# A change to a kernel

A Trainium2 kernel in raw Bass. Each change is traced through the code before it is run; then its result is given, and at the end why.

## The inputs

From the reference program:

~~~python
kernel_name = 'mk_conv_seq_d2_conv_nchw512_r2_c64233'
~~~

The reference program's inputs, by name, type and shape:

~~~text
x: float32 [8, 256, 48, 48]
L0_conv_Wk: float32 [256, 256]
L0_conv_bk: float32 [256]
L0_conv_Wq: float32 [256, 256]
L0_conv_bq: float32 [256]
L0_conv_Wv: float32 [256, 256]
L0_conv_bv: float32 [256]
L0_conv_Wp: float32 [256, 256]
L0_conv_bp: float32 [256]
L1_conv_w_qkv: float32 [768, 256]
L1_conv_w_dw: float32 [768, 1, 5, 5]
L1_conv_w_pw: float32 [96, 8, 8]
L1_conv_w_proj: float32 [256, 512]
L1_conv_bn_gamma: float32 [256]
L1_conv_bn_beta: float32 [256]
~~~

## The kernel

This version passes the check below. Parts that the changes do not touch are left out, as marked.

~~~python
from contextlib import ExitStack
import concourse.bass as bass
from concourse import mybir
from concourse.alu_op_type import AluOpType as ALU
ACT = mybir.ActivationFunctionType
F32 = mybir.dt.float32
F32R = mybir.dt.float32r
AX = mybir.AxisListType
P = 128
NIMG, C, H, W = 8, 256, 48, 48
HW = H * W
CT = C // P
CHUNK = 8 * W
NCH = HW // CHUNK
HEADS0, HD0 = 8, 32
PAIR = 2 * P
NPAIR = HW // PAIR
DIM, SCALE5 = 8, 5
NU = 6
PARTS = (1, 2, 1, 2, 0, 0)
HALVES = (0, 0, 1, 1, 0, 1)
EPS_ATT, EPS_BN = 1e-15, 1e-5
NG = 8
PY, PX = H // 2, W // 4
PLANE = PY * PX
ROW = PX + 1
PADDED = (PY + 1) * ROW
COLUMNS = (2, 3, 0, 1)
NB = 16
HB = NB // 2
KROWS = 3
OUTS = DIM * NG
WINDOW = PY * ROW
DT, AG = -(-NG * PADDED // P), HW // (2 * P)
DG = -(-DT // 2)
QPAD = DT * P
PRODUCTS = ((0, 0, 0), (0, 1, 0), (2, 0, 1), (2, 1, 1))
SEG = (0, None, DG, 2 * DG)
NTR = 2 * DG
SPIN = HW // 2
SPINS = [[lane // 16 * 16 + 2 * k + lane % 2 for lane in range(32)] for k in range(DIM)]
def slot_of(product):
    _, source, half = PRODUCTS[product]
    return 2 * source + half
def wait_count(eng, sem, value):
    if isinstance(value, int) and value <= 0:
        return
    eng.wait_ge(sem, value)
def settle(eng, value):
    return value if isinstance(value, int) else eng.snap(value)
def image_of(array, i):
    return array[i] if isinstance(i, int) else array[bass.ds(i, 1)].rearrange("o p c t -> p (o c) t")
def cut(array, *shapes):
    pieces, first = [], 0
    for shape in shapes:
        size = 1
        for n in shape:
            size *= n
        names = "abc"[:len(shape)]
        pieces.append(array[:, first:first + size].rearrange(
            f"p ({' '.join(names)}) -> p {' '.join(names)}", **{k: n for k, n in zip(names, shape)}))
        first += size
    return pieces
def phase_l0(nc, dram, sem):
    with ExitStack() as ctx:
        def sb(name, shape, dtype=F32):
            return ctx.enter_context(nc.sbuf_tensor(name, shape, dtype))
        def ps(name, shape):
            return ctx.enter_context(nc.psum_tensor(name, shape, F32))
        xs = sb("xs", [P, 2, CT, HW])
        xhi = sb("xhi", [P, 2, CT, HW], F32R)
        xlo = sb("xlo", [P, 2, CT, HW], F32R)
        wkqv = sb("wkqv", [P, CT, 3 * C])
        whi = sb("whi", [P, CT, 3 * C], F32R)
        wlo = sb("wlo", [P, CT, 3 * C], F32R)
        wp = sb("wp", [P, CT, C])
        bqv = sb("bqv", [P, 2, C])
        bkp = sb("bkp", [P, 2, CT])
        ident = sb("ident0", [P, P])
        mask32 = sb("mask32", [P, P])
        keys = sb("keys", [P, CT, HW])
        nmax = sb("nmax", [P, CT])
        ksum = sb("ksum", [P, CT])
        rk = sb("rk", [P, CT])
        vT = sb("vT", [P, HW // P, C])
        ekT = sb("ekT", [P, 2, 2, C])
        ctxm = sb("ctxm", [P, CT, P])
        qs = sb("qs", [P, NPAIR, 2, HEADS0, HD0])
        qmx = sb("qmx", [P, 2, 2 * HEADS0])
        qsm = sb("qsm", [P, 2, 2 * HEADS0])
        qrc = sb("qrc", [P, 2, 2 * HEADS0])
        mthi = sb("mthi", [P, CT, C], F32R)
        mtlo = sb("mtlo", [P, CT, C], F32R)
        qnhi = sb("qnhi", [P, 2, CT, PAIR], F32R)
        qnlo = sb("qnlo", [P, 2, CT, PAIR], F32R)
        kx = ps("kx", [P, 2, 512])
        qv = ps("qv", [P, 4, 512])
        ep = ps("ep", [P, 2, 512])
        def ebank(n):
            return ep[:, n % 2, :].rearrange("p (t c) -> p t c", t=2)
        (w_in, wkqv_in, w_hi, w_lo, x_in0, x_in1, x_out0, x_out1, hi_ready, lo_ready, k_filled, k_freed, nmax_ready, exp_done,
         qv_filled, v_done, q_added, e_filled, e_freed, ctx_step, ctx_masked, rk_ready, m_filled, mthi_ready, mtlo_ready, qnlo_ready, q_maxed,
         q_shifted, q_exp, q_summed, q_recip, q_ready, x_filled, x1_done) = (
            sem(f"l0_{n}") for n in (
                "w_in wkqv_in w_hi w_lo x_in0 x_in1 x_out0 x_out1 hi_ready lo_ready k_filled k_freed nmax_ready exp_done "
                "qv_filled v_done q_added e_filled e_freed ctx_step ctx_masked rk_ready m_filled mthi_ready mtlo_ready qnlo_ready q_maxed "
                "q_shifted q_exp q_summed q_recip q_ready x_filled x1_done").split())
        x_in, x_out = (x_in0, x_in1), (x_out0, x_out1)
        NW = 5
        NE = 2 * NPAIR
        NK = CT * NCH
        PIECES = 4
        PIECE = HW // PIECES
        x_first = [sem(f"l0_x_first{s}") for s in range(PIECES)]
        def piece(array, par, s):
            return array[:, par, :, s * PIECE:(s + 1) * PIECE]
        def split_input(eng, par, it):
            eng.wait_ge(x_in[1 - par], (it + 1) * 16)
            return 1 - par
        block = ctx.enter_context(nc.Block())
        @block.sync
        def _(sp):
            sp.dma_start(wkqv[:], dram["wkqv"]).then_inc(wkqv_in, 16)
            for s in range(PIECES):
                sp.dma_start(piece(xs, 0, s), dram["x"][0][:, :, s * PIECE:(s + 1) * PIECE]).then_inc(x_first[s], 16)
            for dst, name in ((wp, "wp"), (bqv, "bqv"), (bkp, "bkp"), (ident, "ident"), (mask32, "mask32")):
                sp.dma_start(dst[:], dram[name]).then_inc(w_in, 16)
            sp.dma_start(xs[:, 1], dram["x"][1]).then_inc(x_in[1], 16)
            for it in range(0, NIMG // 2 - 1):
                for par in range(2):
                    written = settle(sp, (2 * it + par + 1) * NPAIR)
                    stored = settle(sp, (it + 1) * 16)
                    here = settle(sp, 2 * it + par)
                    there = settle(sp, 2 * it + par + 2)
                    sp.wait_ge(x1_done, written)
                    sp.dma_start(image_of(dram["x1"], here),
                                 xs[:, par]).then_inc(x_out[par], 16)
                    sp.wait_ge(x_out[par], stored)
                    sp.dma_start(xs[:, par], image_of(dram["x"], there)).then_inc(x_in[par], 16)
            for par in range(2):
                n = NIMG - 2 + par
                sp.wait_ge(x1_done, (n + 1) * NPAIR)
                sp.dma_start(dram["x1"][n], xs[:, par]).then_inc(x_out[par], 16)
            for par in range(2):
# ... lines 145 to 151 stand in the diff
                (lhi, llo), (rhi, rlo) = left, right
                nc.tensor.matmul(out, lhi, rhi, start=start, stop=False, skip_group_check=True)
                nc.tensor.matmul(out, lhi, rlo, start=False, stop=False, skip_group_check=True)
                return nc.tensor.matmul(out, llo, rhi, start=False, stop=stop, skip_group_check=True)
            def image(n, par):
                def x_part(kc, first, size):
                    return tuple(x[:, par, kc, first:first + size] for x in (xhi, xlo))
                def w_part(kc, first, size):
# ... lines 160 to 165 stand in the diff
                        pe.wait_ge(k_freed, n * NK + g - 1)
                    for kc in range(CT):
                        mm = product3(kx[:, (g + 1) % 2, :CHUNK], w_part(kc, m * P, P), x_part(kc, c * CHUNK, CHUNK),
                                      kc == 0, kc == CT - 1)
                    mm.then_inc(k_filled, 1)
                def token_major(g):
                    wait_count(pe, v_done, n * NPAIR + g - 1)
                    wait_count(pe, q_added, n * NPAIR + g - 1)
                    for t in range(2):
                        for kc in range(CT):
                            mm = product3(qv[:, 2 * (g % 2) + t, :], x_part(kc, (2 * g + t) * P, P),
                                          w_part(kc, C, 2 * C), kc == 0, kc == CT - 1)
                    mm.then_inc(qv_filled, 1)
                def turn_keys(g):
                    if g == 0:
                        pe.wait_ge(exp_done, (n + 1) * CT)
                    wait_count(pe, e_freed, n * NE + g - 1)
                    if g < 2:
                        wait_count(pe, qnlo_ready, n * NPAIR)
                    for t in range(2):
                        for h in range(CT):
                            mm = nc.tensor.transpose(ebank(g)[:, t, h * P:(h + 1) * P],
                                                     keys[:, h, (2 * g + t) * P:(2 * g + t + 1) * P], ident[:])
                    mm.then_inc(e_filled, 1)
                def context(g):
                    pe.wait_ge(e_freed, n * NE + g + 1)
                    pe.wait_ge(v_done, n * NPAIR + g + 1)
                    if g == 0:
                        pe.wait_ge(k_freed, (n + 1) * NK)
                    for t in range(2):
                        for h in range(CT):
                            mm = nc.tensor.matmul(kx[:, 0, h * P:(h + 1) * P],
                                                  vT[:, 2 * g + t, h * P:(h + 1) * P],
                                                  ekT[:, g % 2, t, h * P:(h + 1) * P],
                                                  start=(g == 0 and t == 0 and h == 0),
                                                  stop=(g == NPAIR - 1 and t == 1), skip_group_check=True)
                    mm.then_inc(ctx_step, 1)
                def turn_queries(g):
                    k = NPAIR + g
                    pe.wait_ge(q_ready, n * NPAIR + g + 1)
                    pe.wait_ge(e_freed, n * NE + k - 1)
                    if g >= 2:
                        pe.wait_ge(qnlo_ready, n * NPAIR + g - 1)
                    for t in range(2):
                        for h in range(CT):
                            src = qs[:, g, t, 4 * h:4 * h + 4, :].rearrange("p a b -> p (a b)")
                            mm = nc.tensor.transpose(ebank(k)[:, h, t * P:(t + 1) * P], src, ident[:])
                    mm.then_inc(e_filled, 1)
# ... lines 214 to 234 stand in the diff
                        turn_keys(g - 2)
                    if g >= 3:
                        context(g - 3)
                for g in range(NPAIR - 2, NPAIR):
                    turn_keys(g)
                    context(g - 1)
                turn_queries(0)
                context(NPAIR - 1)
                turn_queries(1)
                pe.wait_ge(ctx_masked, n + 1)
                for h in range(CT):
                    mm = nc.tensor.matmul(kx[:, 1, h * C:(h + 1) * C], ctxm[:, h], wp[:, h],
# ... lines 247 to 254 stand in the diff
            for it in range(1, NIMG // 2):
                for par in range(2):
                    image(2 * it + par, par)
        @block.scalar
        def _(act):
            act.wait_ge(wkqv_in, 16)
            nc.scalar.copy(whi[:], wkqv[:]).then_inc(w_hi, 1)
            def high(par, s):
                nc.scalar.copy(piece(xhi, par, s), piece(xs, par, s)).then_inc(hi_ready, 1)
            for s in range(PIECES):
                act.wait_ge(x_first[s], 16)
                high(0, s)
            act.wait_ge(w_in, 16 * NW)
            def image(n, par, it, nxt):
                def exponentials(g):
                    act.wait_ge(e_filled, n * NE + g + 1)
                    wait_count(act, ctx_step, n * NPAIR + g - 1)
                    nc.scalar.copy(ekT[:, g % 2], ebank(g)).then_inc(e_freed, 1)
                def exp_q(g):
                    act.wait_ge(q_shifted, n * NPAIR + g + 1)
                    nc.scalar.activation(qs[:, g], qs[:, g], ACT.Exp).then_inc(q_exp, 1)
                wait_count(act, e_filled, n * NE)
                for g in range(NK):
                    m, c = g // NCH, g % NCH
                    act.wait_ge(k_filled, n * NK + g + 1)
                    nc.scalar.activation(keys[:, m, c * CHUNK:(c + 1) * CHUNK], kx[:, (g + 1) % 2, :CHUNK],
                                         ACT.Identity, bias=bkp[:, 0, m:m + 1]).then_inc(k_freed, 1)
                wait_count(act, rk_ready, n)
                for m in range(CT):
                    act.wait_ge(nmax_ready, n * CT + m + 1)
                    nc.scalar.activation(keys[:, m, :], keys[:, m, :], ACT.Exp, bias=nmax[:, m:m + 1],
                                         accum_out=ksum[:, m:m + 1]).then_inc(exp_done, 1)
                for g in range(NPAIR):
# ... lines 288 to 297 stand in the diff
                    act.wait_ge(e_filled, n * NE + NPAIR + g + 1)
                    wait_count(act, x_filled, n * NPAIR + (g - 1 if g >= 2 else 0))
                    nc.scalar.copy(qnhi[:, g % 2], ebank(NPAIR + g)).then_inc(e_freed, 1)
                for g in range(2):
                    queries(g)
                act.wait_ge(m_filled, n + 1)
                act.wait_ge(rk_ready, n + 1)
                wait_count(act, mtlo_ready, n * CT)
                wait_count(act, x_filled, n * NPAIR)
                for h in range(CT):
                    nc.scalar.activation(mthi[:, h], kx[:, 1, h * C:(h + 1) * C], ACT.Copy, scale=rk[:, h:h + 1]
                                         ).then_inc(mthi_ready, 1)
                for g in range(2, NPAIR):
                    queries(g)
            for par in range(2):
                image(par, par, 0, True)
            for it in range(1, NIMG // 2 - 1):
                for par in range(2):
                    image(2 * it + par, par, it, True)
            for par in range(2):
                image(NIMG - 2 + par, par, NIMG // 2 - 1, par == 0)
        @block.gpsimd
        def _(pool):
            def low(n, par, s):
# ... lines 322 to 329 stand in the diff
                    qh = qs[:, g].rearrange("p t h d -> p (t h) d")
                    nc.gpsimd.tensor_tensor(qh, qh, qrc[:, g % 2].rearrange("p (h o) -> p h o", o=1).to_broadcast(
                        [P, 2 * HEADS0, HD0]), ALU.mult).then_inc(q_ready, 1)
                if nxt:
                    for s in range(PIECES):
                        low(n + 1, 1 - par, s)
            for par in range(2):
                image(par, par, True)
            for it in range(1, NIMG // 2 - 1):
                for par in range(2):
                    image(2 * it + par, par, True)
            for par in range(2):
                image(NIMG - 2 + par, par, par == 0)
        @block.vector
# ... lines 344 to 349 stand in the diff
                    dve.wait_ge(qv_filled, n * NPAIR + g + 1)
                    if g == 0:
                        wait_count(dve, ctx_step, n * NPAIR)
                    nc.vector.tensor_tensor(vT[:, 2 * g:2 * g + 2, :], qv[:, 2 * (g % 2):2 * (g % 2) + 2, C:2 * C],
                                            bqv[:, 1:2, :].to_broadcast([P, 2, C]), ALU.add).then_inc(v_done, 1)
                def shift_q(g):
                    if g == 0:
                        wait_count(dve, e_filled, n * NE)
                    q = qs[:, g].rearrange("p t h d -> p t (h d)")
                    qh = qs[:, g].rearrange("p t h d -> p (t h) d")
                    nc.vector.tensor_tensor(q, qv[:, 2 * (g % 2):2 * (g % 2) + 2, 0:C],
                                            bqv[:, 0:1, :].to_broadcast([P, 2, C]), ALU.add).then_inc(q_added, 1)
                    dve.wait_ge(q_added, n * NPAIR + g + 1)
                    nc.vector.tensor_reduce(qmx[:, g % 2], qh, AX.X, ALU.max).then_inc(q_maxed, 1)
                    dve.wait_ge(q_maxed, n * NPAIR + g + 1)
                    nc.vector.tensor_tensor(qh, qh, qmx[:, g % 2].rearrange("p (h o) -> p h o", o=1).to_broadcast(
                        [P, 2 * HEADS0, HD0]), ALU.subtract).then_inc(q_shifted, 1)
                def sum_q(g):
                    qh = qs[:, g].rearrange("p t h d -> p (t h) d")
                    dve.wait_ge(q_exp, n * NPAIR + g + 1)
                    nc.vector.tensor_reduce(qsm[:, g % 2], qh, AX.X, ALU.add).then_inc(q_summed, 1)
                    dve.wait_ge(q_summed, n * NPAIR + g + 1)
                    wait_count(dve, q_ready, n * NPAIR + g - 1)
                    nc.vector.reciprocal(qrc[:, g % 2], qsm[:, g % 2]).then_inc(q_recip, 1)
                def low_q(g):
                    dve.wait_ge(e_freed, n * NE + NPAIR + g + 1)
                    wait_count(dve, x_filled, n * NPAIR + (g - 1 if g >= 2 else 0))
                    nc.vector.tensor_tensor(qnlo[:, g % 2], ebank(NPAIR + g), qnhi[:, g % 2].bitcast(F32),
                                            ALU.subtract).then_inc(qnlo_ready, 1)
                def add_x(g):
                    dve.wait_ge(x_filled, n * NPAIR + g + 1)
                    for m in range(CT):
                        xt = xs[:, par, m, g * PAIR:(g + 1) * PAIR]
                        last = nc.vector.scalar_tensor_tensor(out=xt, in0=kx[:, g % 2, m * PAIR:(m + 1) * PAIR],
                                                              scalar=bkp[:, 1, m:m + 1], in1=xt,
                                                              op0=ALU.add, op1=ALU.add)
                    last.then_inc(x1_done, 1)
                wait_count(dve, exp_done, n * CT)
                for m in range(CT):
                    dve.wait_ge(k_freed, n * NK + (m + 1) * NCH)
                    nc.vector.tensor_reduce(nmax[:, m:m + 1], keys[:, m, :], AX.X, ALU.max,
                                            negate=True).then_inc(nmax_ready, 1)
                for g in range(NPAIR):
                    values(g)
                    shift_q(g)
                    if g >= 1:
                        sum_q(g - 1)
                sum_q(NPAIR - 1)
                dve.wait_ge(exp_done, (n + 1) * CT)
                wait_count(dve, mthi_ready, n * CT)
                wait_count(dve, mtlo_ready, n * CT)
                nc.vector.reciprocal(rk[:], ksum[:]).then_inc(rk_ready, 1)
                dve.wait_ge(ctx_step, (n + 1) * NPAIR)
                nc.vector.tensor_tensor(ctxm[:], kx[:, 0, 0:CT * P].rearrange("p (h k) -> p h k", h=CT),
                                        mask32[:].rearrange("p (o k) -> p o k", o=1).to_broadcast([P, CT, P]),
                                        ALU.mult).then_inc(ctx_masked, 1)
# ... lines 406 to 413 stand in the diff
                for g in range(NPAIR):
                    if 1 <= g < NPAIR - 1:
                        low_q(g + 1)
                    add_x(g)
            for par in range(2):
                image(par, par)
            for it in range(1, NIMG // 2):
                for par in range(2):
                    image(2 * it + par, par)
def phase_l1(nc, dram, sem, bnst, q, x1, work, early):
    with ExitStack() as ctx:
        def sb(name, shape, dtype=F32):
            return ctx.enter_context(nc.sbuf_tensor(name, shape, dtype))
        def ps(name, shape):
            return ctx.enter_context(nc.psum_tensor(name, shape, F32))
        wqkv = sb("wqkv", [P, CT, NU, P])
        wproj = sb("wproj", [P, 4, C])
        taps = sb("taps", [P, 2, NB, DIM + KROWS * NG])
        wc = sb("wc", [P, NB, KROWS, DIM, NG])
        ident = sb("ident1", [P, P])
        mask8 = sb("mask8", [P, 2, P])
        headsel = sb("headsel", [P, 2, 2, 32])
        spread = sb("spread", [P, 2, 4, P], F32R)
        qpad, rep, kva, stage, vkraw = cut(work, (2, QPAD), (2, NB * PADDED + ROW), (2, HW), (2, HB // 2, PLANE), (2, P + 1))
        rcp = work[:, 5 * CT * HW:5 * CT * HW + 2 * CHUNK]
        kvT = sb("kvT", [P, 2, 2, 2, P + 1])
        vkm = sb("vkm", [P, 2, P])
        vkmT = sb("vkmT", [P, 2, P])
        dsel = sb("dsel", [P, 4, 2, 32])
        mt = sb("mt1", [P, 4, C])
        rhi = sb("rhi", [P, 2, CHUNK], F32R)
        rlo = sb("rlo", [P, 2, CHUNK], F32R)
        spun = sb("spun", [P, 2, SPIN])
        sums = sb("sums", [P, 2, DIM])
        vkd = sb("vkd", [P, 2, DIM + 1])
        pj = ps("pj", [P, 2, 512])
        cv = ps("cv", [P, 2, 512])
        tr = ps("tr", [P, 2, 512])
        vk = ps("vk", [P, 512])
        ao = ps("ao", [P, 512])
        (w_in, w_first, taps_in0, taps_in1, x_in, zeroed, ones_set, wc_ready, pj_filled, pj_freed, rep_in0, rep_in1,
         padded_out0, padded_out1, cv_filled, cv_freed, lay_stored0, lay_stored1, lay_stored2, lay_stored3, lay_done0, lay_done1, lay_done2, lay_done3, spun_ready, spun_summed, vkd_ready, tr_filled, tr_freed, vk_step, vk_freed,
         vkm_ready, dsel_ready, sa_filled, sa_freed, sb_filled, sb_freed, den_filled, den_freed, r_ready,
         bc_filled, bc_freed, q_copied, rhi_ready, rlo_ready, spread_ready, y_filled, y_freed, bn_done, y_out) = (
            sem(f"l1_{n}") for n in (
                "w_in w_first taps_in0 taps_in1 x_in zeroed ones_set wc_ready pj_filled pj_freed rep_in0 rep_in1 "
                "padded_out0 padded_out1 cv_filled cv_freed lay_stored0 lay_stored1 lay_stored2 lay_stored3 lay_done0 lay_done1 lay_done2 lay_done3 spun_ready spun_summed vkd_ready tr_filled tr_freed vk_step vk_freed "
                "vkm_ready dsel_ready sa_filled sa_freed sb_filled sb_freed den_filled den_freed r_ready "
                "bc_filled bc_freed q_copied rhi_ready rlo_ready spread_ready y_filled y_freed bn_done y_out").split())
        taps_in = (taps_in0, taps_in1)
        rep_in, padded_out = (rep_in0, rep_in1), (padded_out0, padded_out1)
        lay_stored, lay_done = ((lay_stored0, lay_stored1), (lay_stored2, lay_stored3)), ((lay_done0, lay_done1), (lay_done2, lay_done3))
        NFIRST, NW = 1, 5
        last_image = NIMG - 1
        NDEN = NCH // 2
        NREP, NLAY = 16, 16
        Y_CHUNKS = {1: (0, 1), 2: (2, 3), 3: (4, 5)}
        SPREADS = {(0, 5): range(0, 2), (0, 6): range(2, 5), (0, 7): range(5, 8),
                   **{(1, j): range(8 + 2 * j, 10 + 2 * j) for j in range(NG)}}
        spread_raw = stage.rearrange("p h j n -> p (h j n)")[:, 0:8 * P].rearrange("p (c j h) -> p c j h", c=2, j=4)
        def inner(b, plane):
            first = plane * PADDED + ROW
            return qpad[:, b, first:first + WINDOW].rearrange("p (r c) -> p r c", c=ROW)[
                :, :, (0 if plane % 4 >= 2 else 1):(PX if plane % 4 >= 2 else PX + 1)]
        def reps_at(i, u):
            return (NU // 2 * i + u // 2 + 1) * NREP
        def laid_at(i, u):
            return (NU // 2 * i + u // 2 + 1) * NLAY
        def tiles_of(p, g):
            return range(min(2, DT - 2 * g) if PRODUCTS[p][1] == 0 else 2)
        def raw_slot(p):
            return 1 if p == 2 else 0
        def groups_of(p):
            return DG if PRODUCTS[p][1] == 0 else AG
        def bc_bank(i, k):
            return (cv if i is last_image and k % 4 >= 2 else tr)[:, k % 2]
        def y_bank(k):
            return (cv if k % 4 < 2 else tr)[:, k % 2]
        def shares(groups, first, last):
            return [range(groups * max(0, min(c, last) - first) // (last - first),
                          groups * max(0, min(c + 1, last) - first) // (last - first)) for c in range(NG)]
# ... lines 495 to 498 left out
        def _(sp):
# ... lines 500 to 503 left out
            sp.dma_start(spread_raw, dram["spread"]).then_inc(w_in, 16)
            for dst, name in ((wproj, "wproj"), (ident, "ident"), (mask8, "mask8"), (headsel, "headsel")):
                sp.dma_start(dst[:], dram[name]).then_inc(w_in, 16)
# ... lines 507 to 536 left out
            def image(i, nxt):
                for u in range(NU):
                    if u + 2 < NU or nxt:
# ... lines 540 to 547 left out
                    if u == 3 and nxt:
                        sp.wait_ge(pj_filled, i * (NU * NG) + NU * NG)
                        sp.dma_start(x1[:], dram["x1"][i + 1]).then_inc(x_in, 16)
                    if u + 2 < NU or nxt:
# ... lines 552 to 555 left out
            def store_y(at, chunks):
                span = slice(chunks[0] * CHUNK, (chunks[-1] + 1) * CHUNK)
# ... lines 558 to 576 left out
        def _(pe):
            pe.wait_ge(w_first, 16 * NFIRST)
            def project(i, u, chunks=range(NG)):
                if u == 0:
                    pe.wait_ge(x_in, 16 * i + 16)
                for c in chunks:
                    g = i * (NU * NG) + u * NG + c
                    wait_count(pe, pj_freed, g - 1)
                    for kc in range(CT):
                        mm = nc.tensor.matmul(pj[:, c % 2, :PLANE], wqkv[:, kc, u, :],
                                              x1[:, kc, c * PLANE:(c + 1) * PLANE],
                                              start=(kc == 0), stop=(kc == CT - 1))
                    mm.then_inc(pj_filled, 1)
            def convolve(i, u, j):
# ... lines 591 to 597 left out
                for dy in range(KROWS):
                    for b in range(2):
                        first = (2 * j + b) * PADDED + dy * ROW
                        window = rep[:, u % 2, first:first + WINDOW].rearrange("p (r c) -> p r c", c=ROW)[:, :, 0:PX]
                        mm = nc.tensor.matmul(cv[64 * b:64 * b + 64, j % 2, :PLANE],
                                              wc[:, 2 * j + b, dy].rearrange("p c o -> p (c o)"), window,
                                              start=(dy == 0), stop=(dy == KROWS - 1), skip_group_check=True)
                mm.then_inc(cv_filled, 1)
            def product(i, p, groups):
# ... lines 607 to 609 left out
                def step(g):
# ... lines 611 to 614 left out
                    for t in tiles_of(p, g):
                        mm = nc.tensor.matmul(vk[:, 0:P + 1], kvT[:, g % 2, 0, t, 0:P], kvT[:, g % 2, 1, t, :],
                                              start=(g == 0 and t == 0), stop=(g == last and t == tiles_of(p, g)[-1]))
                    mm.then_inc(vk_step, 1)
                for g in groups:
# ... lines 620 to 628 left out
                    for t in tiles_of(p, g):
                        for kv in range(2):
                            first = (2 * g + t) * P
                            src = (kva if source else qpad)[:, kv, first:first + P]
                            mm = nc.tensor.transpose(tr[:, g % 2, (2 * kv + t) * P:(2 * kv + t + 1) * P], src, ident[:])
                    mm.then_inc(tr_filled, 1)
# ... lines 635 to 642 left out
            def project_product(i, p):
                pe.wait_ge(sa_freed, 4 * i + p + 1)
                wait_count(pe, sb_freed, 4 * i + p)
                nc.tensor.matmul(ao[:, P:P + C], vkmT[:, p % 2, :], wproj[:, slot_of(p), :],
                                 start=True, stop=True, skip_group_check=True).then_inc(sb_filled, 1)
            def denominators(i, d):
# ... lines 649 to 658 left out
                for e in range(2):
                    for j in range(4):
                        c = 2 * d + e
                        mm = nc.tensor.matmul(ao[32 * j:32 * j + 32, 0:CHUNK], dsel[:, j, e, :],
                                              q[:, j, c * CHUNK:(c + 1) * CHUNK], start=(e == 0), stop=(e == 1),
                                              skip_group_check=True)
                mm.then_inc(den_filled, 1)
            def spread_out(i, ks):
                for k in ks:
# ... lines 668 to 678 left out
                    nc.tensor.matmul(bc_bank(i, k)[:, :CHUNK], spread[:, c % 2, j, :], rhi[:, d % 2, :],
                                     start=True, stop=False)
                    nc.tensor.matmul(bc_bank(i, k)[:, :CHUNK], spread[:, c % 2, j, :], rlo[:, d % 2, :],
                                     start=False, stop=True).then_inc(bc_filled, 1)
            def output(i, chunks, u):
# ... lines 684 to 687 left out
                for c in chunks:
                    for m in range(CT):
# ... lines 690 to 692 left out
                        for j in range(4):
                            mm = nc.tensor.matmul(y_bank(k)[:, :CHUNK], mt[:, j, m * P:(m + 1) * P],
                                                  q[:, j, c * CHUNK:(c + 1) * CHUNK], start=(j == 0), stop=(j == 3))
                        mm.then_inc(y_filled, 1)
            def image(i, prev, nxt):
                for u in range(NU):
# ... lines 699 to 724 left out
                    for c in range(NG):
                        if u + 2 < NU or nxt:
# ... lines 727 to 739 left out
            pe.wait_ge(w_in, 16 * NW)
# ... lines 741 to 754 left out
        def _(act):
# ... lines 756 to 781 left out
            def convolve(i, u, j):
# ... lines 783 to 785 left out
                nc.scalar.activation(stage[:, j // 4, j % 4], cv[:, j % 2, :PLANE], ACT.Copy if PARTS[u] == 2 else ACT.Relu
# ... lines 787 to 803 left out
            def round_reciprocals(i, d):
                act.wait_ge(r_ready, i * NDEN + d + 1)
                wait_count(act, bc_filled, 4 * NCH * i + (8 if d == 2 else 0))
                nc.scalar.copy(rhi[:, d % 2, :], rcp[:, (d % 2) * CHUNK:(d % 2 + 1) * CHUNK]).then_inc(rhi_ready, 1)
# ... lines 808 to 810 left out
            def project_product(i, p):
# ... lines 812 to 814 left out
                nc.scalar.copy(mt[:, slot_of(p), :], ao[:, P:P + C]).then_inc(sb_freed, 1)
            def output(i, chunks):
                for c in chunks:
                    for m in range(CT):
                        act.wait_ge(y_filled, 2 * NCH * i + 2 * c + 2)
                        nc.scalar.copy(q[:, 2 + m, c * CHUNK:(c + 1) * CHUNK], y_bank(2 * c + m)[:, :CHUNK]
                                       ).then_inc(y_freed, 1)
            def image(i, prev, nxt):
                for u in range(NU):
# ... lines 824 to 847 left out
                    for c in range(NG):
                        if u + 2 < NU or nxt:
# ... lines 850 to 863 left out
            act.wait_ge(w_in, 16 * NW)
# ... lines 865 to 875 left out
        def _(pool):
# ... lines 877 to 879 left out
            pool.wait_ge(w_in, 16 * NW)
# ... lines 881 to 910 left out
            def attend(i, ds):
                for d in ds:
                    pool.wait_ge(rhi_ready, i * NDEN + d + 1)
                    wait_count(pool, bc_filled, 4 * NCH * i + (8 if d == 2 else 0))
                    nc.gpsimd.tensor_tensor(rlo[:, d % 2, :], rcp[:, (d % 2) * CHUNK:(d % 2 + 1) * CHUNK],
                                            rhi[:, d % 2, :].bitcast(F32), ALU.subtract).then_inc(rlo_ready, 1)
# ... lines 917 to 938 left out
        def _(dve):
            def spin(i, p, share):
                first = (2 * i + p // 2) * 16
                kc, vc = kva[:, 0], kva[:, 1]
# ... lines 943 to 946 left out
                def turn(t):
                    piece = slice(t // DIM * SPIN, (t // DIM + 1) * SPIN)
                    wait_count(dve, spun_summed, first + t - 1)
                    nc.vector.stream_shuffle(spun[:, t % 2], vc[:, piece], SPINS[t % DIM]).then_inc(spun_ready, 1)
                def add(t):
                    piece = slice(t // DIM * SPIN, (t // DIM + 1) * SPIN)
                    out = (sums[:, 0] if t < DIM else sums[:, 1])[:, t % DIM:t % DIM + 1]
                    dve.wait_ge(spun_ready, first + t + 1)
                    nc.vector.scalar_tensor_tensor(out=spun[:, t % 2], in0=kc[:, piece], scalar=1.0, in1=spun[:, t % 2],
# ... lines 956 to 962 left out
                if share[-1] == 15:
                    wait_count(dve, dsel_ready, 4 * (i - 1) + p + 1)
                    nc.vector.tensor_reduce(vkd[:, p // 2, DIM:DIM + 1], kc, AX.X, ALU.add)
                    dve.wait_ge(spun_summed, first + 16)
                    nc.vector.tensor_tensor(vkd[:, p // 2, 0:DIM], sums[:, 0], sums[:, 1], ALU.add).then_inc(vkd_ready, 1)
            def reciprocals(i, d):
                dve.wait_ge(den_filled, i * NDEN + d + 1)
                wait_count(dve, rlo_ready, i * NDEN + (1 if d == 2 else 0))
                r = rcp[:, (d % 2) * CHUNK:(d % 2 + 1) * CHUNK]
                nc.vector.tensor_scalar(r, ao[:, 0:CHUNK], EPS_ATT, None, ALU.add).then_inc(den_freed, 1)
                dve.wait_ge(den_freed, i * NDEN + d + 1)
                nc.vector.reciprocal(r, r).then_inc(r_ready, 1)
            def normalize(i, ks):
                for k in ks:
                    c, j = k // 4, k % 4
                    dve.wait_ge(bc_filled, 4 * NCH * i + k + 1)
                    qc = q[:, j, c * CHUNK:(c + 1) * CHUNK]
                    nc.vector.tensor_tensor(qc, qc, bc_bank(i, k)[:, :CHUNK], ALU.mult).then_inc(bc_freed, 1)
            def statistics(i, chunks):
                for c in chunks:
                    for m in range(CT):
                        dve.wait_ge(y_freed, 2 * NCH * i + 2 * c + m + 1)
                        nc.vector.bn_stats(bnst_at(i, m, c), q[:, 2 + m, c * CHUNK:(c + 1) * CHUNK]).then_inc(bn_done, 1)
# ... lines 986 to 1018 left out
def phase_out(nc, dram, sem, bnst, q, x1, early):
    with ExitStack() as ctx:
# ... lines 1021 to 1058 left out
        def _(act):
# ... lines 1060 to 1062 left out
            for k in range(NIMG):
# ... lines 1064 to 1066 left out
                for m in range(CT):
                    last = nc.scalar.activation(y[:, m], y[:, m], ACT.Identity, bias=sh[:, m:m + 1], scale=sc[:, m:m + 1])
                last.then_inc(scaled, 1)
        @block.vector
        def _(dve):
# ... lines 1072 to 1088 left out
            nc.vector.tensor_tensor(sh[:], gb[:, 1], t0[:], ALU.subtract).then_inc(stat, 1)
# ... lines 1090 to 1093 left out
def build(nc, dram):
    with ExitStack() as ctx:
# ... lines 1096 to 1101 left out
        work = ctx.enter_context(nc.sbuf_tensor("work", [P, 5 * CT * HW + 2 * CHUNK], F32))
# ... lines 1103 to 1107 left out
def layouts(inputs):
# ... lines 1109 to 1116 left out
    out["wkqv"] = wkqv.reshape(CT, P, 3 * C).transpose(1, 0, 2)
    out["wp"] = a["L0_conv_Wp"].T.reshape(CT, P, C).transpose(1, 0, 2)
    out["bqv"] = np.broadcast_to(np.stack([a["L0_conv_bq"], a["L0_conv_bv"]]), (P, 2, C))
# ... lines 1120 to 1146 left out
    wproj = a["L1_conv_w_proj"].T.reshape(2, 2, P, C)
# ... lines 1148 to 1154 left out
def kernel(**inputs):
# ... lines 1156 to 1172 left out
    return _np.ascontiguousarray(got.transpose(0, 2, 1, 5, 3, 6, 4)).reshape(NIMG, C, H, W)
~~~

## The check

Each version is built for the chip and then run in the instruction-level simulator with its race detector on. The run must end, and the outputs must be finite and agree with the reference within bounds. A version can fail by a data race, a semaphore race, a deadlock, NaN or inf, wrong values, a read of memory that it has not written, or a refusal by the build. The simulator fills memory that was never written with NaN and refuses most reads of bytes that still belong to an earlier tile.

## Change 1, to the kernel above

~~~diff
--- before.py
+++ after.py
@@ -145,7 +145,6 @@
                 sp.wait_ge(x_out[par], 16 * NIMG // 2)
         @block.tensor
         def _(pe):
-            pe.wait_ge(w_in, 16 * NW)
             pe.wait_ge(w_hi, 1)
             pe.wait_ge(w_lo, 1)
             def product3(out, left, right, start, stop):
@@ -160,6 +159,10 @@
                     return tuple(w[:, kc, first:first + size] for w in (whi, wlo))
                 def key_group(g):
                     m, c = g // NCH, g % NCH
+                    if n == 0 and m == 0:
+                        pieces = -(-(c + 1) * CHUNK // PIECE)
+                        pe.wait_ge(hi_ready, pieces)
+                        pe.wait_ge(lo_ready, pieces)
                     if g < 2:
                         wait_count(pe, x1_done, n * NPAIR - 1 + g)
                     else:
@@ -214,21 +217,24 @@
                 def x1_group(g):
                     pe.wait_ge(e_freed, n * NE + NPAIR + g + 1)
                     pe.wait_ge(qnlo_ready, n * NPAIR + g + 1)
-                    if g == 0:
-                        pe.wait_ge(mthi_ready, (n + 1) * CT)
-                        pe.wait_ge(mtlo_ready, (n + 1) * CT)
                     if g >= 2:
                         pe.wait_ge(x1_done, n * NPAIR + g - 1)
-                    for m in range(CT):
-                        for kc in range(CT):
+                    for kc in range(CT):
+                        if g == 0:
+                            pe.wait_ge(mthi_ready, n * CT + kc + 1)
+                            pe.wait_ge(mtlo_ready, n * CT + kc + 1)
+                        for m in range(CT):
                             mm = product3(kx[:, g % 2, m * PAIR:(m + 1) * PAIR],
                                           tuple(a[:, kc, m * P:(m + 1) * P] for a in (mthi, mtlo)),
                                           tuple(a[:, g % 2, kc, :] for a in (qnhi, qnlo)), kc == 0, kc == CT - 1)
                     mm.then_inc(x_filled, 1)
-                pe.wait_ge(hi_ready, (n + 1) * PIECES)
-                pe.wait_ge(lo_ready, (n + 1) * PIECES)
+                if n:
+                    pe.wait_ge(hi_ready, (n + 1) * PIECES)
+                    pe.wait_ge(lo_ready, (n + 1) * PIECES)
                 for g in range(NK):
                     key_group(g)
+                if n == 0:
+                    pe.wait_ge(w_in, 16 * NW)
                 for g in range(NPAIR):
                     token_major(g)
                     if g >= 2:
@@ -247,8 +253,8 @@
                                           start=True, stop=True, skip_group_check=True)
                 mm.then_inc(m_filled, 1)
                 for g in range(NPAIR):
-                    if 1 <= g < NPAIR - 1:
-                        turn_queries(g + 1)
+                    if g < NPAIR - 2:
+                        turn_queries(g + 2)
                     x1_group(g)
             for par in range(2):
                 image(par, par)
@@ -288,10 +294,10 @@
                     if g >= 2:
                         exponentials(g - 2)
                     exp_q(g)
-                    if nxt and 5 <= g < 5 + PIECES:
-                        if g == 5:
+                    if nxt and 3 <= g < 3 + PIECES:
+                        if g == 3:
                             wait_count(act, qv_filled, n * NPAIR)
-                        high(split_input(act, par, it), g - 5)
+                        high(split_input(act, par, it), g - 3)
                 for g in range(NPAIR - 2, NPAIR):
                     exponentials(g)
                 def queries(g):
@@ -322,8 +328,6 @@
                 pool.wait_ge(hi_ready, n * PIECES + s + 1)
                 nc.gpsimd.tensor_tensor(piece(xlo, par, s), piece(xs, par, s), piece(xhi, par, s).bitcast(F32),
                                         ALU.subtract).then_inc(lo_ready, 1)
-            for s in range(PIECES):
-                low(0, 0, s)
             def image(n, par, nxt):
                 for g in range(NPAIR):
                     pool.wait_ge(q_recip, n * NPAIR + g + 1)
@@ -344,6 +348,10 @@
         def _(dve):
             dve.wait_ge(w_hi, 1)
             nc.vector.tensor_tensor(wlo[:], wkqv[:], whi[:].bitcast(F32), ALU.subtract).then_inc(w_lo, 1)
+            for s in range(PIECES):
+                dve.wait_ge(hi_ready, s + 1)
+                nc.vector.tensor_tensor(piece(xlo, 0, s), piece(xs, 0, s), piece(xhi, 0, s).bitcast(F32),
+                                        ALU.subtract).then_inc(lo_ready, 1)
             dve.wait_ge(w_in, 16 * NW)
             def image(n, par):
                 def values(g):
@@ -406,8 +414,8 @@
                 low_q(0)
                 low_q(1)
                 dve.wait_ge(rk_ready, n + 1)
-                dve.wait_ge(mthi_ready, (n + 1) * CT)
                 for h in range(CT):
+                    dve.wait_ge(mthi_ready, n * CT + h + 1)
                     nc.vector.scalar_tensor_tensor(out=mtlo[:, h], in0=kx[:, 1, h * C:(h + 1) * C], scalar=rk[:, h:h + 1],
                                                    in1=mthi[:, h].bitcast(F32), op0=ALU.mult, op1=ALU.subtract
                                                    ).then_inc(mtlo_ready, 1)
~~~

### Trace

1. The diff, in order:
   - PE loses its opening `pe.wait_ge(w_in, 16 * NW)`.
   - `key_group` gains waits on `hi_ready` and `lo_ready` for n=0, m=0.
   - `x1_group` swaps its loops so `kc` is outside and `m` inside. The `mthi_ready`/`mtlo_ready` waits become per-`kc`. Memory: `kx[:, g % 2]`, `mthi`, `mtlo`, `qnhi`, `qnlo`.
   - The whole-image hi/lo wait is kept only for n>0; `w_in` is awaited after image 0's key groups.
   - `turn_queries(g + 2)` for g<7 replaces `turn_queries(g + 1)` for 1≤g<8 (`ep` banks).
   - ACT's `high` pieces move from g=5..8 to g=3..6.
   - Pool loses the four `low(0, 0, s)` calls; DVE gains the same subtraction into `xlo`, incrementing `lo_ready`.
   - DVE's `mtlo` waits become per-`h`, reading `kx[:, 1]`.

2. Which operands could PE now read before `w_in`? Before the moved wait it runs only key groups, which read `whi`, `wlo`, `xhi`, `xlo`. The weights are guarded by `w_hi` and `w_lo`, which remain. `ident` and `wp` are first used by `turn_keys` and the projection, after the moved wait. ACT still waits `w_in` before reading `bkp`, and SP issues those loads without waiting on compute. Closed.

3. Are the piece counts right? CHUNK=384 and PIECE=576. `-(-(c + 1) * CHUNK // PIECE)` gives 1, 2, 2, 3, 4, 4 for c=0..5. The chunk ends are 384, 768, 1152, 1536, 1920, 2304, and the covered ends are 576, 1152, 1152, 1728, 2304, 2304. Each chunk is covered. For m=1 all four pieces have already been awaited, so `token_major` is covered too.

4. Do two producers of `lo_ready` confuse a wait? DVE supplies counts 1..4 and Pool supplies 5 onwards. Pool's first `low(1, ...)` follows its loop over `q_recip`. That needs DVE's `reciprocal`, which needs `qv_filled`, which needs PE past `pe.wait_ge(lo_ready, pieces)` with pieces=4. Pool therefore cannot satisfy the first four counts.
   - DVE's operands `xs`, `xhi.bitcast(F32)` and `xlo` are all SBUF and start at partition 0, like the preceding `wlo` instruction. ACT wrote `xhi` under `hi_ready`, and ACT itself had waited on `x_first[s]`. Closed.

5. Does moving `high` to g=3 overwrite live data or hang? At g=3 `wait_count(act, qv_filled, n * NPAIR)` shows that image n-1 has finished `token_major`, the last reader of its `xhi` and `xlo`. `split_input` then awaits the reload of the other slot. That reload needs image n-1's `x1_done`, and DVE finishes that `add_x` loop before entering image n. For n=1 the wait is `x_in[0] >= 16`, supplied by SP's it=0, par=0 reload. No cycle.

6. Does the earlier `turn_queries` deadlock or overwrite a bank?
   - g=0: query 2 uses k=11, bank 1, last used by query 0 (k=9). It awaits `e_freed >= n*18+10` and `qnlo_ready >= n*9+1`; `queries(0)` and `low_q(0)` supply both before the x1 loop.
   - g=3: query 5 awaits `qnlo_ready >= n*9+4`, that is `low_q(3)`. DVE runs it in trip 2, after `add_x(1)`, and it needs `x_filled >= n*9+2`. PE issued `x1_group(1)` earlier.
   - g=6: query 8 awaits `low_q(6)`, DVE trip 5, after `add_x(4)`, which `x1_group(4)` feeds.
   
   Queries 2..8 are each issued once. The lookahead closes.

7. Do the per-half waits cover the reads of `mthi` and `mtlo`? ACT writes `mthi[:, h]` in order h=0, 1, and DVE likewise writes `mtlo[:, h]`. At g=0, `kc` awaits count n*2+kc+1 of each, matching `a[:, kc, ...]`. By `x1_group(1)`, which writes bank 1, the kc=1 waits have already shown that both readers of `kx[:, 1]` are finished. Data coverage holds.

8. May ACT and DVE now read bank `kx[:, 1]` together? After the first `mthi_ready`, DVE may read columns 0..255 while ACT reads columns 256..511 for h=1. Nothing orders those two reads; the removed wait for count (n+1)*CT did. The PSUM page of the Trainium skill says that two engines reading one bank and quadrant at once collide, even at disjoint columns. This is a real hardware hazard. It is a read against a read, so it does not change a value by ordinary dependence. Whether the detector reports this pair is not settled by the printed lines.

9. Does the loop swap keep the accumulation right? `x1_group` writes `kx[:, g % 2, m * PAIR:(m + 1) * PAIR]` with PAIR=256. So m=0 takes columns 0..255 and m=1 takes 256..511: 2048 bytes, one whole bank. `product3` passes `start` to its first matmul, and `start` is `kc == 0`. By hand for g=0:
   - kc=0, m=0: the first matmul has start=True. It clears the bank's bits and writes columns 0..255; two more matmuls accumulate there.
   - kc=0, m=1: the first matmul again has start=True. The PSUM page states that such a matmul clears written bits over the whole 2 KiB bank in the quadrants written. All 128 partitions are written, so the bits of columns 0..255 become clear while their data stays.
   - kc=1, m=0: `start=False` meets clear bits, so the first matmul overwrites columns 0..255. The next two accumulate onto that. The whole kc=0 contribution is gone.
   - kc=1, m=1: its bits are set, so it accumulates correctly.

10. Was the old order safe? With m outside, m=0 had finished both `kc` passes before m=1's start cleared its bits, and completed data survives a bit clear. The `context` code also limits its start to `g == 0 and t == 0 and h == 0`, one start for two column groups in a bank. The swapped loop has two open groups in one bank, both with start. `skip_group_check=True` is passed on all three matmuls of `product3`, so the group check is off.

11. Does the loss reach the output? The middle trip g=4 (bank 0) and the last g=8 (bank 0) repeat the sequence, as do the odd trips in bank 1. `add_x` adds `kx[:, g % 2, 0:256]` to `xs[:, par, 0]`. Output channels 0..127 thus lose the contraction over query channels 0..127, four of the eight heads, at every position of every image. That sum is stored to `x1` and feeds the second layer. The values stay finite. The tolerance is not printed, but a missing half contraction is far from rounding, and the hi/lo splitting aims at near-fp32 accuracy.

12. Weighing: the startup waits, producer change, earlier splitting and query lookahead close. The two open groups in one `kx` bank lose a partial sum on every schedule. The unordered ACT/DVE reads of `kx[:, 1]` are a second fault, which could be reported earlier if the detector counts read against read. The forecast is finite but wrong values, with a bank conflict as the alternative.

Verdict before the run: it gives wrong values (chance of passing: 4 in 100).

### Result

The version failed with a data race.

~~~text
PsumBankConflict: PSUM bank conflict (core 0): DVE READ(kx) and the earlier Activation READ(kx) both use PSUM bank 1, partitions 0-31, and nothing orders them: the earlier instruction is Activation instruction #45 and engine DVE is only synchronized with Activation instructions through #44.
Prior Instruction I-4325 : ACT Activation out=[dt.float32r@mthi_set+256:[[512, 128], [1, 256]]] in=[dt.float32@kx_set+768:[[1024, 128], [1, 256]], 0, dt.float32@rk_set+1:[[2, 128], [1, 1]], 0] func=ActivationFunctionType.Copy  update:S[l0_mthi_ready]++1
Current Instruction I-5492 : DVE TensorScalarPtr wait:S[l0_mthi_ready]>=1 out=[dt.float32r@mtlo_set:[[512, 128], [1, 256]]] in=[dt.float32@kx_set+512:[[1024, 128], [1, 256]], dt.float32@rk_set:[[2, 128], [1, 1]], dt.float32@mthi_set:[[512, 128], [1, 256]]] op0=AluOpType.mult reverse0=False op1=AluOpType.subtract reverse1=False apply_transpose=False is_tensor_scalar_addr=False is_scalar_tensor_tensor=True is_tensor_tensor_scan=False negate_second_output=False  update:S[l0_mtlo_ready]++1
~~~

## Trying a fix

Step 8 found it: Activation I-4325 reads `kx` +768 (h=1) while DVE I-5492, waiting only `l0_mthi_ready` >= 1, reads +512, both in bank 1. DVE must await both copies. Step 9's second `start` in one bank is mended too, by starting only at `m == 0`.

~~~diff
--- before.py
+++ after.py
@@ -227,5 +227,6 @@
                             mm = product3(kx[:, g % 2, m * PAIR:(m + 1) * PAIR],
                                           tuple(a[:, kc, m * P:(m + 1) * P] for a in (mthi, mtlo)),
-                                          tuple(a[:, g % 2, kc, :] for a in (qnhi, qnlo)), kc == 0, kc == CT - 1)
+                                          tuple(a[:, g % 2, kc, :] for a in (qnhi, qnlo)),
+                                          kc == 0 and m == 0, kc == CT - 1)
                     mm.then_inc(x_filled, 1)
                 if n:
@@ -415,6 +416,6 @@
                 low_q(1)
                 dve.wait_ge(rk_ready, n + 1)
+                dve.wait_ge(mthi_ready, (n + 1) * CT)
                 for h in range(CT):
-                    dve.wait_ge(mthi_ready, n * CT + h + 1)
                     nc.vector.scalar_tensor_tensor(out=mtlo[:, h], in0=kx[:, 1, h * C:(h + 1) * C], scalar=rk[:, h:h + 1],
                                                    in1=mthi[:, h].bitcast(F32), op0=ALU.mult, op1=ALU.subtract
~~~

DVE reads `kx[:, 1]` only after both ACT copies, which need nothing from `mtlo` of the same image, so no cycle arises. The single start clears the bank; m=1 then overwrites clear bits and kc=1 accumulates in both halves. PE's per-`kc` waits and the query lookahead stay. The remaining risk is a fault in the left-out lines that the first stop hid; a pass is likely. Chance of passing: 88 in 100.

The patched version passed the check.

The run confirms that the patched version meets the check, though it was not run on a chip. Waiting for both `mthi` copies cures the unordered pair and gives up the overlap of DVE's h=0 read with ACT's h=1 copy. Placing the h=1 half in another bank, its earlier readers and its next writer ordered, could keep that overlap. The `m == 0` hunk was not tested alone.

## Why change 1 failed

The check counts two engines' unordered accesses to one PSUM bank and quadrant as a conflict, as the Trainium skill's PSUM page does for the chip, disjoint columns and reads against reads included. The single wait for `(n + 1) * CT` kept DVE out until ACT had finished.

By the same page a `start` clears the written bits, not the data, of a whole bank in the quadrants that it writes, so two open groups there may have only one, on the first matmul issued; `m` outside had closed the first.

A chip would be exposed to the bank conflict: that page measures wrong data and `PSUM_COLLISION` when such reads overlap in time.

The trace in hindsight. Step 12 ranked the outcomes the wrong way round, after step 8 had found the exact pair. Step 8 left open "Whether the detector reports this pair", and step 12 put the fault with certain wrong values first. But the check lists a data race among its failures, and the page that step 8 cites counts reads against reads. DVE's read of `kx[:, 1]` precedes the `add_x` results and the output comparison, so the unordered pair is met first.

Step 9's fault is not refuted: the first run stopped before any values were compared, and the patched version removes the second start with `kc == 0 and m == 0`. The wrong values themselves were not seen in a run.

Step 7's coverage of the data and step 11's "four of the eight heads", one 128-channel half at `HD0` = 32, stand.

To carry over. When one wait for several writes is split into one wait per part, check whether the consumer, on another engine, now accesses a PSUM bank and quadrant that the producer still accesses for the next part: disjoint columns and read against read still count as a conflict.
